# A change to a kernel

A Trainium2 kernel in Tile for eight cores. Each change is traced through the code before it is run; then its result is given, and at the end why.

## The inputs

From the reference program:

~~~python
kernel_name = 'mk_cond_seq_d2_seqx_r2_2882f8'
~~~

The reference program's inputs, by name, type and shape, before any split over the cores:

~~~text
x: bfloat16 [2, 2048, 512]
cond_1024: bfloat16 [2, 512]
L0_cond_w_scale: bfloat16 [512, 512]
L0_cond_w_offset: bfloat16 [512, 512]
L0_cond_wq: bfloat16 [512, 512]
L0_cond_wk: bfloat16 [512, 512]
L0_cond_wv: bfloat16 [512, 512]
L0_cond_wo: bfloat16 [512, 512]
L0_cond_mlp_ln_scale: bfloat16 [512]
L0_cond_w1: bfloat16 [512, 2048]
L0_cond_w2: bfloat16 [2048, 512]
L1_cond_attention_weights: bfloat16 [512, 16]
L1_cond_temperature: bfloat16 [1, 1, 16]
L1_cond_values: bfloat16 [512, 16, 64]
L1_cond_operator: bfloat16 [1024, 512]
L1_cond_ff1: bfloat16 [1024, 512]
L1_cond_ff1_bias: bfloat16 [1, 1, 512]
L1_cond_ff2: bfloat16 [512, 512]
L1_cond_ff2_bias: bfloat16 [1, 1, 512]
L1_cond_ln_gamma: bfloat16 [512]
L1_cond_ln_beta: bfloat16 [512]
~~~

## The kernel

This version passes the check below. Parts that the changes do not touch are left out, as marked.

~~~python
import numpy as np
import concourse.bass as bass
from concourse import mybir
dt = mybir.dt
F32, F16, BF16, I32 = dt.float32, dt.float16, dt.bfloat16, dt.int32
AF = mybir.ActivationFunctionType
ALU = mybir.AluOpType
AX = mybir.AxisListType
PSUM = bass.MemoryType.PSUM
GROUPS = [list(range(8))]
ET = mybir.EngineType
DELTA = 70.0
SUM_LIMIT = 1e32
QSCALE = float(1.0 / np.sqrt(512.0))
GELU_C = float(np.sqrt(2.0 / np.pi))
def input_shard_spec():
    b = ("core_a",)
    h = ("core_b", "hbm")
    return {
        "x": (b, None, None),
        "cond_1024": (b, None),
        "L0_cond_wq": (None, h),
        "L0_cond_wk": (None, h),
        "L0_cond_wv": (None, h),
        "L1_cond_operator": (("core_a", "core_b", "hbm"), None),
    }
def _tables():
# ... lines 28 to 32 left out
    cos = np.tile(np.repeat(np.cos(grid), 2, axis=0), (4, 1))
    sin = np.tile(np.repeat(np.sin(grid), 2, axis=0), (4, 1))
# ... lines 35 to 55 left out
class Timeline:
    def __init__(self):
        self.at = {}
    def add(self, base, steps):
        for off, f in steps:
            self.at.setdefault(base + off, []).append(f)
    def run(self, hs):
        for f in self.at.pop(hs, []):
            f()
    def rest(self):
        for hs in sorted(self.at):
            self.run(hs)
def kernel(tc, ins, outs):
    nc = tc.nc
    out = outs[0]
    V, S, G, T, SY = nc.vector, nc.scalar, nc.gpsimd, nc.tensor, nc.sync
# ... lines 72 to 75 left out
    with (
# ... lines 77 to 80 left out
        tc.tile_pool(name="ps_s", bufs=2, space=PSUM) as pss,
        tc.tile_pool(name="ps_y", bufs=1, space=PSUM) as psy,
        tc.tile_pool(name="ps_m", bufs=2, space=PSUM) as psm,
    ):
        def mps(dtype=F32):
            return psm.tile([128, 512], dtype, tag="m", name="m_ps")
        order = tc.manual_schedule(engines={ET.PE, ET.Activation, ET.DVE, ET.SP, ET.Pool})
        order.__enter__()
        xr = ins["x"][0].rearrange("(r c p) d -> c p r d", r=4, c=4, p=128)
        xall = ap.tile([128, 4, 4, 512], BF16, name="xall", tag="xt")
        xt = [xall[:, tb] for tb in range(4)]
        SY.dma_start(out=xt[0], in_=xr[0])
        wqkv = wp.tile([128, 4, 384], BF16, name="wqkv", tag="wqkv")
        condT = wp.tile([128, 4], BF16, name="condT")
        wso = wp.tile([128, 8, 512], BF16, name="wso", tag="wso")
        c16s = wp.tile([128, 512], F16, name="c16s")
        css = wp.tile([128, 2, 2048], F16, name="css", tag="cs")
        S.dma_start(out=condT[:], in_=ins["cond_1024"][0].rearrange("(t p) -> p t", p=128))
        S.dma_start(out=c16s[:], in_=c16_d[:])
        SY.dma_start(out=wso[:, 0:4, :], in_=ins["L0_cond_w_scale"].rearrange("(t p) n -> p t n", p=128))
        for i, n in enumerate(("k", "q", "v")):
            S.dma_start(out=wqkv[:, :, 128 * i:128 * i + 128],
                        in_=ins["L0_cond_w" + n].rearrange("(t p) n -> p t n", p=128))
# ... lines 104 to 111 left out
        def loadw(ap_, shape, name, tag=None, pieces=1):
            t = wp.tile(shape, BF16, name=name, **({"tag": tag} if tag else {}))
            src, n = ap_.rearrange("(t p) n -> p t n", p=128), shape[1] // pieces
            return t, [lambda i=i: G.dma_start(out=t[:, n * i:n * i + n], in_=src[:, n * i:n * i + n])
                       for i in range(pieces)]
        def small_loads():
            d = {}
            steps = []
            for key, src, shape, tag, pieces in (
                    ("wo", ins["L0_cond_wo"], [128, 4, 512], None, 1),
                    ("w1", ins["L0_cond_w1"], [128, 4, 2048], "w1", 4),
                    ("w2", ins["L0_cond_w2"], [128, 16, 512], "w2", 4),
                    ("aw", ins["L1_cond_attention_weights"], [128, 4, 16], None, 1),
                    ("ff2", ins["L1_cond_ff2"], [128, 4, 512], None, 1)):
                d[key], st = loadw(src, shape, key, tag, pieces)
                steps += st
            d["sels"] = wp.tile([16, 1024], F16, name="sels")
            steps.append(lambda: G.dma_start(out=d["sels"][:], in_=sel_d[:]))
            def colvec(ap1, n, name):
                t = wp.tile([128, n], BF16, name=name)
                f = wp.tile([128, n], F32, name=name + "f")
                steps.append(lambda: G.dma_start(out=t[:], in_=ap1.rearrange("(t p) -> p t", p=128)))
                casts.append(lambda: G.tensor_copy(out=f[:], in_=t[:]))
                return f
            casts = []
            d["lnsc"] = colvec(ins["L0_cond_mlp_ln_scale"], 4, "lnsc")
            d["f1b"] = colvec(ins["L1_cond_ff1_bias"][0, 0], 4, "f1b")
            tmpb = wp.tile([128, 16], BF16, name="tmpb")
            steps.append(lambda: G.dma_start(out=tmpb[:], in_=ins["L1_cond_temperature"][0].broadcast_to([128, 16])))
            d["temp"] = tmpb
            rows = wp.tile([128, 3, 512], BF16, name="rows", tag="wqkv")
            def rowvec(ap1, i):
                steps.append(lambda: G.dma_start(
                    out=rows[:, i, :], in_=ap1.rearrange("(o n) -> o n", o=1).broadcast_to([128, 512])))
                return rows[:, i, :]
            d["f2b"] = rowvec(ins["L1_cond_ff2_bias"][0, 0], 0)
            d["gam"] = rowvec(ins["L1_cond_ln_gamma"], 1)
            d["bet"] = rowvec(ins["L1_cond_ln_beta"], 2)
            return d, steps + casts
        def late_loads(d):
            st = []
            def piece(i):
                if i == 0:
                    d["ff1"], a = loadw(ins["L1_cond_ff1"], [128, 8, 512], "ff1", "wso", 2)
                    d["val"], b = loadw(ins["L1_cond_values"].rearrange("d h k -> d (h k)"), [128, 4, 1024], "val",
                                        "cs", 2)
                    st.extend(a + b)
                st[i]()
            return [lambda i=i: piece(i) for i in range(4)]
        def sp_loads(d):
            pid = SY.partition_id()
            d["xo"] = ap.tile([128, 4, 512], BF16, name="xo")
            SY.dma_start(out=d["xo"][:], in_=ins["x"][0, bass.ds((pid % 4) * 512, 512), :]
                         .rearrange("(t p) d -> p t d", p=128))
            d["pcs"] = wp.tile([128, 20], F32, name="pcs")
            SY.dma_start(out=d["pcs"][:], in_=pc_d[bass.ds(pid, 1)].rearrange("a p f -> (a p) f"))
            d["opT"] = wp.tile([128, 4, 128], BF16, name="opT")
            SY.dma_start_transpose(out=d["opT"][:], in_=ins["L1_cond_operator"][:, :])
        gb = (V.partition_id() // 4) * 4
        ones = wp.tile([128, 32], BF16, name="ones")
        V.memset(ones[:], 1.0)
        eps5 = wp.tile([128, 1], F32, name="eps5")
        V.memset(eps5[:], 1e-5)
        eps6 = wp.tile([128, 1], F32, name="eps6")
        V.memset(eps6[:], 1e-6)
        kp = ap.tile([128, 2, 2048], F16, name="kp", tag="kp")
        qpall = ap.tile([128, 4, 2, 512], F16, name="qpall")
        qp = [qpall[:, j] for j in range(4)]
        for i, t in enumerate((kp, qpall)):
            for hh in range(2):
                G.dma_start(out=t[64 * hh + 32:64 * hh + 64].rearrange("p a b -> p (a b)" if i == 0 else "p a b c -> p (a b c)"),
                            in_=pads_d[i])
        ysend = [ap.tile([128, 8, 128], F16, name=f"ysend{j}") for j in range(2)] * 2
        yrecv = [ap.tile([128, 8, 128], F16, name=f"yrecv{j}") for j in range(4)]
        v16 = ap.tile([128, 16, 128], BF16, name="v16")
        def rsqrt_newton(dst, var, n, eps, its=2, V=V):
            v = tp.tile([128, n], F32, name="nw_v")
            i = tp.tile([128, n], I32, name="nw_i")
            a = tp.tile([128, n], F32, name="nw_a")
            nc.vector.tensor_scalar(v[:], var, eps, None, op0=ALU.add)
            nc.vector.tensor_single_scalar(i[:], v[:].bitcast(I32), 1, op=ALU.logical_shift_right)
            nc.vector.tensor_scalar(dst.bitcast(I32), i[:], -1, 1597463007, op0=ALU.mult, op1=ALU.add)
            for _ in range(its):
                V.tensor_tensor(out=a[:], in0=dst, in1=dst, op=ALU.mult)
                V.tensor_tensor(out=a[:], in0=a[:], in1=v[:], op=ALU.mult)
                V.tensor_scalar(a[:], a[:], -0.5, 1.5, op0=ALU.mult, op1=ALU.add)
                V.tensor_tensor(out=dst, in0=dst, in1=a[:], op=ALU.mult)
        D = {}
        xn, xnT = {}, {}
        def ln_dve_stats(tb):
            st = tp.tile([128, 4, 6], F32, name="st")
            mv = tp.tile([128, 4, 2], F32, name="mv")
            rstd = tp.tile([128, 4], F32, name="rstd")
            def stat(t):
                V.bn_stats(out=st[:, t, :], in_=xt[tb][:, t, :])
                V.bn_aggr(out=mv[:, t, :], in_=st[:, t, :])
            def fin():
                rsqrt_newton(rstd[:], mv[:, :, 1], 4, 1e-5)
                xn[tb] = tp.tile([128, 4, 512], F16, name="xn", tag="g4")
            def apply(t):
                V.tensor_scalar(xn[tb][:, t, :], xt[tb][:, t, :], mv[:, t, 0:1], rstd[:, t:t + 1],
                                op0=ALU.subtract, op1=ALU.mult)
            return ([lambda t=t: stat(t) for t in range(4)] + [fin]
                    + [lambda t=t: apply(t) for t in range(4)])
        def ln_early(tb, n_dve):
            st = tp.tile([128, 4, 6], F32, name="st")
            mv = tp.tile([128, 4, 2], F32, name="mv")
            sx = tp.tile([128, 4], F32, name="sx")
            sxx = tp.tile([128, 4], F32, name="sxx")
            m2 = tp.tile([128, 4], F32, name="m2")
            rstd = tp.tile([128, 4], F32, name="rstd")
            nmr = tp.tile([128, 4], F32, name="nmr")
            def stat(t):
                if t < n_dve:
                    V.bn_stats(out=st[:, t, :], in_=xt[tb][:, t, :])
                    V.bn_aggr(out=mv[:, t, :], in_=st[:, t, :])
                    return
                junk = tp.tile([128, 512], BF16, name="junk", tag="h2")
                S.activation(junk[:], xt[tb][:, t, :], AF.Copy, accum_out=sx[:, t:t + 1])
                S.activation(junk[:], xt[tb][:, t, :], AF.Square, accum_out=sxx[:, t:t + 1])
            def fin():
                c = slice(n_dve, 4)
                V.tensor_scalar(mv[:, c, 0], sx[:, c], 1.0 / 512, None, op0=ALU.mult)
                V.tensor_tensor(out=m2[:, c], in0=mv[:, c, 0], in1=mv[:, c, 0], op=ALU.mult)
                V.scalar_tensor_tensor(out=mv[:, c, 1], in0=sxx[:, c], scalar=1.0 / 512, in1=m2[:, c],
                                       op0=ALU.mult, op1=ALU.subtract)
                S.activation(rstd[:], mv[:, :, 1], AF.Sqrt, bias=eps5[:])
                V.reciprocal(out=rstd[:], in_=rstd[:])
                V.scalar_tensor_tensor(out=nmr[:], in0=mv[:, :, 0], scalar=-1.0, in1=rstd[:], op0=ALU.mult, op1=ALU.mult)
                xn[tb] = tp.tile([128, 4, 512], F16, name="xn", tag="g4")
            def apply(t, act):
                if act:
                    S.activation(xn[tb][:, t, :], xt[tb][:, t, :], AF.Identity, scale=rstd[:, t:t + 1],
                                 bias=nmr[:, t:t + 1])
                else:
                    V.tensor_scalar(xn[tb][:, t, :], xt[tb][:, t, :], mv[:, t, 0:1], rstd[:, t:t + 1],
                                    op0=ALU.subtract, op1=ALU.mult)
            return stat, fin, apply
        def xbar(tb):
            xnT[tb] = tp.tile([128, 4, 512], F16, name="xnT")
            for t in range(4):
                SY.dma_start_transpose(out=xnT[tb][:, :, 128 * t:128 * t + 128], in_=xn[tb][:, t, :])
        warm = wp.tile([128, 1], F32, name="warm")
# ... lines 255 to 260 left out
        so = wp.tile([128, 8], F32, name="so")
        off16 = wp.tile([128, 4, 1], F16, name="off16")
        w16 = wp.tile([128, 4, 384], F16, name="w16")
        ob = wp.tile([128, 2], F32, name="ob")
        obv = wp.tile([128, 128], F32, name="obv")
        def cond_mm(i):
            for m in range(4):
                for k in range(4):
                    T.matmul(so_ps[:, 4 * i + m:4 * i + m + 1], lhsT=wso[:, 4 * i + k, 128 * m:128 * m + 128],
                             rhs=condT[:, k:k + 1], start=(k == 0), stop=(k == 3))
# ... lines 271 to 274 left out
        V.tensor_copy(out=so[:, 0:4], in_=so_ps[:, 0:4])
        for k in range(4):
            V.tensor_scalar(w16[:, k, :], wqkv[:, k, :], so[:, k:k + 1], None, op0=ALU.mult)
        xnT[0] = tp.tile([128, 4, 512], F16, name="xnT")
        for d in range(4):
            tps = psy.tile([128, 512], F16, name="t_ps", tag=("z_ps" if d % 2 else "y_ps"))
# ... lines 281 to 287 left out
        V.tensor_copy(out=off16[:, :, 0], in_=so_ps[:, 4:8])
# ... lines 289 to 296 left out
        V.tensor_copy(out=ob[:, 0:1], in_=ob_ps[:, 128:129])
        V.tensor_scalar(ob[:, 1:2], ob_ps[:, 129:130], QSCALE, None, op0=ALU.mult)
        V.tensor_copy(out=obv[:], in_=ob_ps[:, 0:128])
        def qkv(tb, early=False):
            blk = slice(512 * tb, 512 * tb + 512)
            raw = {}
            st = []
            def proj(i):
                ps = mps()
                for k in range(4):
                    T.matmul(ps[:], lhsT=w16[:, k, 128 * i:128 * i + 128], rhs=xnT[tb][:, k, :],
                             start=(k == 0), stop=(k == 3))
                raw[i] = tp.tile([128, 512], F16, name="raw", tag="u0")
                if early:
                    S.activation(raw[i][:], ps[:], AF.Identity, scale=QSCALE if i else 1.0, bias=ob[:, i:i + 1])
                else:
                    V.tensor_scalar(raw[i][:], ps[:], QSCALE if i else 1.0, ob[:, i:i + 1], op0=ALU.mult, op1=ALU.add)
            def rope(i):
                ps = mps()
                T.matmul(ps[:], lhsT=rot, rhs=raw[i][:], start=True, stop=True)
                t1 = tp.tile([128, 512], F16, name="t1", tag="u1")
                t2 = tp.tile([128, 512], F16, name="t2", tag="u2")
                (V if early else G).tensor_tensor(out=t1[:], in0=raw[i][:], in1=css[:, 0, blk], op=ALU.mult)
                V.tensor_tensor(out=t2[:], in0=ps[:], in1=css[:, 1, blk], op=ALU.mult)
                raw[i] = tp.tile([128, 512], F16, name="kq", tag="kq")
                V.tensor_tensor(out=raw[i][:], in0=t1[:], in1=t2[:], op=ALU.add)
            def pad(i, h):
                hh, p = h % 2, h // 2
                if i:
                    G.tensor_copy(out=qp[tb][64 * hh:64 * hh + 32, p, :], in_=raw[i][32 * h:32 * h + 32, :])
                else:
                    G.tensor_copy(out=kp[64 * hh:64 * hh + 32, p, blk], in_=raw[i][32 * h:32 * h + 32, :])
            vps = {}
            def vproj(t0):
                if t0 == 0:
                    vps[0] = mps()
                for t in (t0, t0 + 1):
                    for k in range(4):
                        T.matmul(vps[0][:, 128 * t:128 * t + 128], lhsT=xnT[tb][:, k, 128 * t:128 * t + 128],
                                 rhs=w16[:, k, 256:384], start=(k == 0), stop=(k == 3))
            def vout():
                V.tensor_tensor(out=v16[:, 4 * tb:4 * tb + 4, :], in0=vps[0][:].rearrange("p (a b) -> p a b", a=4),
                                in1=obv[:].rearrange("p (o b) -> p o b", o=1).broadcast_to([128, 4, 128]), op=ALU.add)
            def pads(i):
                for h in range(4):
                    if early and h < 3:
                        hh, p = h % 2, h // 2
                        dst = qp[tb][64 * hh:64 * hh + 32, p, :] if i else kp[64 * hh:64 * hh + 32, p, blk]
                        if h == 2 and i:
                            S.copy(dst, raw[i][32 * h:32 * h + 32, :])
                        else:
                            V.tensor_copy(out=dst, in_=raw[i][32 * h:32 * h + 32, :])
                    else:
                        pad(i, h)
            return [(0, lambda: proj(0)), (1, lambda: proj(1)), (2, lambda: rope(0)), (3, lambda: rope(1)),
                    (3, lambda: pads(0)), (4, lambda: vproj(0)), (5, lambda: vproj(2)), (5, vout), (5, lambda: pads(1))
                    ] if not early else [(0, lambda: proj(0)), (0, lambda: proj(1)), (0, lambda: rope(0)),
                                         (0, lambda: pads(0)), (0, lambda: rope(1)), (0, lambda: pads(1)),
                                         (0, lambda: vproj(0)), (0, lambda: vproj(2)), (0, vout)]
        def rowmax(j):
            mx = tp.tile([128, 4, 4], F32, name="mx")
            cn = tp.tile([128, 4, 4], F16, name="cn")
            def one(r, h):
                ps = mps()
                hh, p = h % 2, h // 2
                T.matmul(ps[:], lhsT=qp[j][64 * hh:64 * hh + 64, p, 128 * r:128 * r + 128],
                         rhs=kp[64 * hh:64 * hh + 64, p, 0:512], start=True, stop=True)
                V.reduce_max(mx[:, r, h:h + 1], ps[:], axis=AX.X)
            def fin():
                if j == 0:
                    cz = tp.tile([128, 4, 4, 32], F16, name="cz", tag="x1")
                    G.memset(cz[:], 0.0)
                    V.tensor_scalar(cz[:, :, :, 0], mx[:], -1.0, -DELTA, op0=ALU.mult, op1=ALU.add)
                    ps = mps()
                    for r in range(4):
                        T.matmul(ps[:, 128 * r:128 * r + 128], lhsT=cz[:, r].rearrange("p a b -> p (a b)"), rhs=ident,
                                 start=True, stop=True)
                    for h in range(4):
                        hh, p = h % 2, h // 2
                        (S.copy if p else V.tensor_copy)(qp[0][64 * hh + 32:64 * hh + 33, p, :], ps[32 * h:32 * h + 1, :])
                    return
                V.tensor_scalar(cn[:], mx[:], -1.0, -DELTA, op0=ALU.mult, op1=ALU.add)
                ps = mps()
                for r in range(4):
                    T.matmul(ps[0:4, 128 * r:128 * r + 128], lhsT=cn[:, r, :], rhs=ident, start=True, stop=True)
                crow = tp.tile([4, 512], F16, name="crow", tag="h2T")
                V.tensor_copy(out=crow[:], in_=ps[0:4, :])
                for h in range(4):
                    hh, p = h % 2, h // 2
                    SY.dma_start(out=qp[j][64 * hh + 32:64 * hh + 33, p, :], in_=crow[h:h + 1, :])
            return [lambda r=r, h=h: one(r, h) for h in range(4) for r in range(4)] + [fin]
        for _, f in qkv(0, early=True):
            f()
        for t in range(4):
            stat1(t)
        rm = rowmax(0)
        for f in rm[:8]:
            f()
        fin1()
        for t in range(4):
            apply1(t, True)
        xbar(1)
        for f in rm[8:]:
            f()
        S.activation(warm[:], eps5[:], AF.Exp)
        pts, ysum = {}, {}
        def scores(j, kt, p):
            if p == 0:
                pts[j, kt] = ptp.tile([128, 4, 512], BF16, name="pt")
            ps = pss.tile([128, 1024], F32, tag="s", name="s_ps")
            for hh in range(2):
                T.matmul(ps[:, 512 * hh:512 * hh + 512], lhsT=kp[64 * hh:64 * hh + 64, p, 128 * kt:128 * kt + 128],
                         rhs=qp[j][64 * hh:64 * hh + 64, p, :], start=True, stop=True)
            S.activation(pts[j, kt][:, 2 * p:2 * p + 2, :].rearrange("p a b -> p (a b)"), ps[:], AF.Exp)
        def pv(j, kt, which):
            if kt == 0 and which == 0:
                ysum[j] = (psy.tile([128, 512], F32, name="y_ps"), psy.tile([128, 512], F32, name="z_ps"))
            acc = ysum[j][which]
            for h in range(4):
                T.matmul(acc[32 * h:32 * h + 32, :], lhsT=(ones[:] if which else v16[:, kt, 32 * h:32 * h + 32]),
                         rhs=pts[j, kt][:, h, :], start=(kt == 0), stop=(kt == 15), tile_position=(0, 32 * h))
        st_ = {}
        def true_max_block(j):
            mxa = tp.tile([128, 4, 4, 2], F32, name="mxa")
            mxt = tp.tile([128, 4, 4], F32, name="mxt")
            cz = tp.tile([128, 4, 4, 32], F16, name="czf", tag="x1")
            for h in range(4):
                hh, p = h % 2, h // 2
                V.memset(qp[j][64 * hh + 32:64 * hh + 33, p, :], 0.0)
            w = pss.tile([128, 1024], F32, tag="s", name="w_ps")
            acc = pss.tile([128, 1024], F32, tag="s", name="acc_ps")
            for h in range(4):
                hh, p = h % 2, h // 2
                for r in range(4):
                    for c in range(2):
                        for i in range(2):
                            n = 1024 * c + 512 * i
                            T.matmul(w[:, 512 * i:512 * i + 512], lhsT=qp[j][64 * hh:64 * hh + 64, p, 128 * r:128 * r + 128],
                                     rhs=kp[64 * hh:64 * hh + 64, p, n:n + 512], start=True, stop=True)
                        V.reduce_max(mxa[:, r, h, c:c + 1], w[:], axis=AX.X)
            V.reduce_max(mxt[:].rearrange("p a b -> p (a b)"), mxa[:].rearrange("p a b c -> p (a b) c"), axis=AX.X)
            V.memset(cz[:], 0.0)
            V.tensor_scalar(cz[:, :, :, 0], mxt[:], -1.0, None, op0=ALU.mult)
            for r in range(4):
                T.matmul(w[:, 128 * r:128 * r + 128], lhsT=cz[:, r].rearrange("p a b -> p (a b)"), rhs=ident,
                         start=True, stop=True)
            for h in range(4):
                hh, p = h % 2, h // 2
                V.tensor_copy(out=qp[j][64 * hh + 32:64 * hh + 33, p, :], in_=w[32 * h:32 * h + 1, 0:512])
            pt = ptp.tile([128, 4, 512], BF16, name="pt")
            for kt in range(16):
                for p in range(2):
                    for hh in range(2):
                        T.matmul(w[:, 512 * hh:512 * hh + 512], lhsT=kp[64 * hh:64 * hh + 64, p, 128 * kt:128 * kt + 128],
                                 rhs=qp[j][64 * hh:64 * hh + 64, p, :], start=True, stop=True)
                    S.activation(pt[:, 2 * p:2 * p + 2, :].rearrange("p a b -> p (a b)"), w[:], AF.Exp)
                for which in range(2):
                    for h in range(4):
                        T.matmul(acc[32 * h:32 * h + 32, 512 * which:512 * which + 512],
                                 lhsT=(ones[:] if which else v16[:, kt, 32 * h:32 * h + 32]),
                                 rhs=pt[:, h, :], start=(kt == 0), stop=(kt == 15), tile_position=(0, 32 * h))
            rf = tp.tile([128, 512], F32, name="rf", tag="x1f")
            V.reciprocal(out=rf[:], in_=acc[:, 512:1024])
            V.tensor_tensor(out=ysend[j][:, bass.ds(gb, 4), :], in0=acc[:, 0:512].rearrange("p (a b) -> p a b", a=4),
                            in1=rf[:].rearrange("p (a b) -> p a b", a=4), op=ALU.mult)
        def norm(j, last=False):
            y_ps, z_ps = ysum[j]
            rs = tp.tile([128, 512], F32, name="rs", tag="rs")
            ys = tp.tile([128, 512], F32, name="ys", tag="rs")
            bad = tp.tile([1, 1], I32, name="bad")
            def range_check(src):
                sm = tp.tile([128, 1], F32, name="sm")
                okb = tp.tile([128, 1], BF16, name="okb")
                V.reduce_max(sm[:], src[:], axis=AX.X)
                V.tensor_scalar(okb[:], sm[:], SUM_LIMIT, None, op0=ALU.is_le)
                ps = mps()
                T.matmul(ps[0:1, 0:1], lhsT=okb[:], rhs=ones[:, 0:1], start=True, stop=True)
                V.tensor_scalar(bad[:], ps[0:1, 0:1], 127.5, None, op0=ALU.is_lt)
            def redo_if_bad():
                fl = nc.values_load(bad[0:1, 0:1], engines=[ET.PE, ET.Activation, ET.DVE], min_val=0, max_val=1)
                with tc.If(fl > 0):
                    true_max_block(j)
            def take():
                V.tensor_copy(out=rs[:], in_=z_ps[:])
                V.tensor_copy(out=ys[:], in_=y_ps[:])
                range_check(rs)
            def piece(r):
                c = slice(128 * r, 128 * r + 128)
                V.reciprocal(out=rs[:, c], in_=rs[:, c])
            def scale(src):
                V.tensor_tensor(out=ysend[j][:, bass.ds(gb, 4), :], in0=src[:].rearrange("p (a b) -> p a b", a=4),
                                in1=rs[:].rearrange("p (a b) -> p a b", a=4), op=ALU.mult)
            if last:
                range_check(z_ps)
                V.reciprocal(out=rs[:], in_=z_ps[:])
                scale(y_ps)
                redo_if_bad()
                send(j)
                return []
            take()
            return [(r, lambda r=r: piece(r)) for r in range(4)] + [(4, lambda: scale(ys)), (4, redo_if_bad),
                                                                    (4, lambda: send(j))]
        def send(j):
            inc = cc.remote_dma_broadcast_einops(yrecv[j][:], ysend[j][:], remote_sem=cc.sems[j],
                                                 rearrange="R p S f -> S p R f")
            cc.wait_inc(cc.sems[j], inc, acquire=[yrecv[j][:]])
        x2b = ap.tile([128, 4, 512], BF16, name="x2b")
        x2T = ap.tile([128, 4, 512], BF16, name="x2T")
        att = ap.tile([128, 4, 16], F32, name="att")
        amax = ap.tile([16, 4], F32, name="amax")
        stat = ap.tile([128, 20], F32, name="stat")
        x2f = ap.tile([128, 4, 512], F16, name="x2f")
        def mlp(j, last):
            L = {}
            def s_wo():
                yT = tp.tile([128, 4, 128], F16, name="yT", tag="yT")
                V.tensor_copy(out=yT[:], in_=yrecv[j][:, bass.ds(gb, 4), :])
                ps = mps()
                for g in range(4):
                    T.matmul(ps[:], lhsT=yT[:, g, :], rhs=D["wo"][:, g, :], start=(g == 0), stop=(g == 3))
                L["x1"] = tp.tile([128, 512], F32, name="x1", tag="x1")
                V.tensor_tensor(out=L["x1"][:], in0=ps[:], in1=D["xo"][:, j, :], op=ALU.add)
            def s_ln():
                x1 = L["x1"]
                st2 = tp.tile([128, 6], F32, name="st2")
                mv2 = tp.tile([128, 2], F32, name="mv2")
                V.bn_stats(out=st2[:], in_=x1[:])
                V.bn_aggr(out=mv2[:], in_=st2[:])
                rstd2 = tp.tile([128, 1], F32, name="rstd2")
                if last:
                    S.activation(rstd2[:], mv2[:, 1:2], AF.Sqrt, bias=eps5[:])
                    V.reciprocal(out=rstd2[:], in_=rstd2[:])
                else:
                    rsqrt_newton(rstd2[:], mv2[:, 1:2], 1, 1e-5, V=G)
                L["mv"], L["rstd"] = mv2, rstd2
            def s_h2():
                x1, mv2, rstd2 = L["x1"], L["mv"], L["rstd"]
                L["x1f"] = tp.tile([128, 512], F32, name="x1f", tag="x1f")
                G.tensor_tensor(out=L["x1f"][:], in0=x1[:], in1=D["f2b"], op=ALU.add)
                L["h2"] = tp.tile([128, 512], F16, name="h2", tag="h2")
                V.tensor_scalar(L["h2"][:], x1[:], mv2[:, 0:1], rstd2[:], op0=ALU.subtract, op1=ALU.mult)
            def s_tr():
                tps = mps(F16)
                for d in range(4):
                    T.transpose(tps[:, 128 * d:128 * d + 128], L["h2"][:, 128 * d:128 * d + 128], ident)
                L["h2T"] = tp.tile([128, 4, 128], F16, name="h2T", tag="h2T")
                for d in range(4):
                    V.tensor_scalar(L["h2T"][:, d, :], tps[:, 128 * d:128 * d + 128], D["lnsc"][:, d:d + 1], None,
                                    op0=ALU.mult)
                L["gT"] = tp.tile([128, 16, 128], BF16, name="gT", tag="g4")
                if not last:
                    L["ub"] = tp.tile([128, 2048], F16, name="ub", tag="xnT")
            def s_w1(f4, half):
# ... lines 550 to 557 left out
                if half == 0:
                    return
                dst = L["gT"][:, 4 * f4:4 * f4 + 4, :].rearrange("p a b -> p (a b)")
                if last:
                    S.activation(dst, ps[:], AF.Gelu_apprx_tanh)
                    return
                V.tensor_copy(out=L["ub"][:, 512 * f4:512 * f4 + 512], in_=ps[:])
            def s_gelu():
                S.activation(L["gT"][:].rearrange("p a b -> p (a b)"), L["ub"][:], AF.Gelu_apprx_tanh)
            def s_w2(f4):
                if f4 == 0:
                    L["o"] = mps()
                for f in range(4 * f4, 4 * f4 + 4):
                    T.matmul(L["o"][:], lhsT=L["gT"][:, f, :], rhs=D["w2"][:, f, :], start=(f == 0), stop=(f == 15))
            def s_x2():
                V.tensor_tensor(out=x2b[:, j, :], in0=L["o"][:], in1=L["x1"][:], op=ALU.add)
            def s_x2f():
                V.tensor_tensor(out=x2f[:, j, :], in0=L["o"][:], in1=L["x1f"][:], op=ALU.add)
            def s_x2t():
                tps = mps(BF16)
                for d in range(4):
                    T.transpose(tps[:, 128 * d:128 * d + 128], x2b[:, j, 128 * d:128 * d + 128], identb[:])
                V.tensor_copy(out=x2T[:, :, 128 * j:128 * j + 128], in_=tps[:].rearrange("p (a b) -> p a b", a=4))
            def s_cum():
                ps = mps()
                for d in range(4):
                    o = ps[:, 128 * d:128 * d + 128]
                    for i in range(j + 1):
                        T.matmul(o, lhsT=x2b[:, i, 128 * d:128 * d + 128],
                                 rhs=tri[:, 0:128] if i == j else tri[:, 128:256], start=(i == 0), stop=(i == j))
                L["cx"] = tp.tile([128, 4, 128], BF16, name="cx", tag="yT")
                cxf = L["cx"][:].rearrange("p a b -> p (a b)")
                (S.copy if last else V.tensor_copy)(cxf, ps[:])
                if last:
                    V.tensor_copy(out=stat[:, 0:4], in_=ps[:].rearrange("p (a b) -> p a b", a=4)[:, :, 127])
            def s_val(m0):
                ps = mps()
                for m in range(4):
                    for d in range(4):
                        T.matmul(ps[:, 128 * m:128 * m + 128],
                                 lhsT=D["val"][:, d, 128 * (m0 + m):128 * (m0 + m) + 128],
                                 rhs=L["cx"][:, d, :], start=(d == 0), stop=(d == 3))
                dst = cum[m0 // 4][:, :, 128 * j:128 * j + 128]
                src = ps[:].rearrange("p (a b) -> p a b", a=4)
                if last and m0:
                    S.copy(dst, src)
                else:
                    V.tensor_copy(out=dst, in_=src)
            def s_att():
                ps = mps()
                for d in range(4):
                    T.matmul(ps[0:16, 0:128], lhsT=D["aw"][:, d, :], rhs=x2T[:, d, 128 * j:128 * j + 128],
                             start=(d == 0), stop=(d == 3))
                for d in range(4):
                    T.matmul(ps[:, 128:144], lhsT=x2T[:, d, 128 * j:128 * j + 128], rhs=D["aw"][:, d, :],
                             start=(d == 0), stop=(d == 3))
                V.reduce_max(amax[:, j:j + 1], ps[0:16, 0:128], axis=AX.X)
                V.tensor_copy(out=att[:, j, :], in_=ps[:, 128:144])
            def s_stat():
                am = tp.tile([16, 1], F32, name="am")
                V.reduce_max(am[:], amax[:], axis=AX.X)
                am2 = tp.tile([16, 16], F32, name="am2")
                V.tensor_scalar(am2[:], ident[0:16, 0:16], am[:], None, op0=ALU.mult)
                ps = mps()
                T.matmul(ps[:, 0:16], lhsT=ones32[0:16, :], rhs=am2[:], start=True, stop=True)
                V.tensor_copy(out=stat[:, 4:20], in_=ps[:, 0:16])
                inc = cc.remote_dma_broadcast_einops(stats[:], stat[:], remote_sem=cc.sems[4], repeat="R p f -> S p R f")
                cc.wait_inc(cc.sems[4], inc, acquire=[stats[:]])
            def s_w1f(f4):
                s_w1(f4, 0)
                s_w1(f4, 1)
            if last:
                steps = [s_wo, s_ln, s_h2, s_tr] + [lambda f4=f4: s_w1f(f4) for f4 in range(4)]
                steps += [lambda: S.activation(warm[:], eps5[:], AF.Exp)]
                steps += [lambda f4=f4: s_w2(f4) for f4 in range(4)]
                return steps + [s_x2, s_x2t, s_cum, s_att, s_stat, s_x2f, lambda: s_val(0), lambda: s_val(4)]
            if j == 2:
                off = (0, 1, 4, 5, 7, 8, 9, 10, 12, 14, 15, 16, 17, 18, 18, 19, 19, 20, 21, 21)
            else:
                off = (0, 1, 5, 6, 8, 10, 12, 14, 16, 18, 20, 22, 24, 26, 26, 27, 28, 29, 30, 31)
            steps = [s_wo, s_ln, s_h2, s_tr] + [lambda f4=f4: s_w1f(f4) for f4 in range(4)] + [s_gelu]
            steps += [lambda f4=f4: s_w2(f4) for f4 in range(4)]
            steps += [s_x2, s_x2f, s_x2t, s_cum, lambda: s_val(0), lambda: s_val(4), s_att]
            return list(zip(off, steps))
        identb = wp.tile([128, 128], BF16, name="identb")
        G.tensor_copy(out=identb[:], in_=ident)
        cumt = ap.tile([128, 8, 512], F32, name="cumt", tag="xt")
        cum = [cumt[:, 0:4], cumt[:, 4:8]]
        for j in range(2):
            G.memset(ysend[j][:], 0.0)
        stats = ap.tile([128, 8, 20], F32, name="stats")
        ones32 = wp.tile([16, 128], F32, name="ones32")
        V.memset(ones32[:], 1.0)
        wof = ap.tile([128, 8, 512], BF16, name="wof")
        wofm = tp.tile([128, 512], BF16, name="wofm", tag="u0")
        f1c = wp.tile([128, 4], F32, name="f1c")
        def fuse_w(part):
            ps = mps()
            if part == 0:
                for k in range(4):
                    T.matmul(ps[:], lhsT=D["opT"][:, k, :], rhs=D["ff1"][:, 4 + k, :], start=(k == 0), stop=(k == 3))
                V.tensor_copy(out=wofm[:], in_=ps[:])
            else:
                for m in range(4):
                    for k in range(4):
                        T.matmul(ps[:, m:m + 1], lhsT=D["ff1"][:, 4 + k, 128 * m:128 * m + 128],
                                 rhs=condT[:, k:k + 1], start=(k == 0), stop=(k == 3))
                V.tensor_tensor(out=f1c[:], in0=ps[:, 0:4], in1=D["f1b"][:], op=ALU.add)
        line = Timeline()
        line.add(0, qkv(1))
        l2, l3 = ln_dve_stats(2), ln_dve_stats(3)
        line.add(0, [(i // 2, f) for i, f in enumerate(l2)] + [(4, lambda: xbar(2))])
        line.add(5, [(i // 2, f) for i, f in enumerate(l3)] + [(4, lambda: xbar(3))])
        line.add(8, qkv(2))
        line.add(15, qkv(3))
        line.add(10, [(i, f) for i, f in enumerate(rowmax(1))])
        def open_coll():
            st_["coll"] = tc.collective(replica_groups=GROUPS, sems=6,
                                        shared_outs=[y[:] for y in yrecv] + [stats[:], wof[:]])
            return st_["coll"].__enter__()
        def fuse_send():
            fuse_w(0)
            inc = cc.remote_dma_broadcast_einops(wof[:], wofm[:], remote_sem=cc.sems[5], repeat="R p f -> S p R f")
            cc.wait_inc(cc.sems[5], inc, acquire=[wof[:]])
            fuse_w(1)
        line.add(10, [(0, lambda: sp_loads(D))])
        dl, steps = small_loads()
        D.update(dl)
        line.add(4, list(enumerate(steps)))
        line.add(25, list(enumerate(late_loads(D))))
        for hs in range(128):
            j, kt, p = hs // 32, (hs % 32) // 2, hs % 2
            if hs == 30:
                cc = open_coll()
            if hs == 44:
                fuse_send()
            scores(j, kt, p)
            if hs >= 3 and p == 1:
                n = (hs - 3) // 2
                pv(n // 16, n % 16, 0)
                pv(n // 16, n % 16, 1)
            if hs >= 32 and hs % 32 == 1:
                line.add(hs + 1, norm(j - 1))
                line.add(hs + (11 if j < 3 else 9), mlp(j - 1, False))
                if j < 3:
                    line.add(hs + 2, [(i + i // 2, f) for i, f in enumerate(rowmax(j + 1))])
            line.run(hs)
        for which in range(2):
            pv(3, 15, which)
        norm(3, True)
        line.rest()
        for f in mlp(3, True):
            f()
        st_["coll"].__exit__(None, None, None)
        fps = [pss.tile([128, 1024], F32, tag="s", name="f_ps") for _ in range(2)]
        fm = [fps[m // 2][:, 512 * (m % 2):512 * (m % 2) + 512] for m in range(4)]
        for m in range(4):
            for k in range(4):
                T.matmul(fm[m], lhsT=D["ff1"][:, k, 128 * m:128 * m + 128], rhs=x2T[:, k, :], start=(k == 0), stop=False)
        pcs = D["pcs"]
        gm8 = tp.tile([128, 8, 16], F32, name="gm8")
        V.tensor_tensor(out=gm8[:], in0=stats[:, :, 4:20],
                        in1=pcs[:, 12:20].rearrange("p (r o) -> p r o", o=1).broadcast_to([128, 8, 16]), op=ALU.add)
        gm = tp.tile([128, 16], F32, name="gm")
        V.reduce_max(gm[:], gm8[:].rearrange("p r h -> p h r"), axis=AX.X)
        def rowb(t2d):
            return t2d.rearrange("p (o h) -> p o h", o=1).broadcast_to([128, 4, 16])
        e = tp.tile([128, 4, 16], F32, name="e")
        V.tensor_tensor(out=e[:], in0=att[:], in1=rowb(gm[:]), op=ALU.subtract)
        V.tensor_tensor(out=e[:], in0=e[:], in1=rowb(D["temp"][:]), op=ALU.mult)
        S.activation(e[:], e[:], AF.Exp)
        pm = tp.tile([128, 4, 8], F32, name="pm")
        V.tensor_tensor(out=pm[:], in0=stats[:, :, 0:4].rearrange("p r d -> p d r"),
                        in1=pcs[:, 4:12].rearrange("p (o r) -> p o r", o=1).broadcast_to([128, 4, 8]), op=ALU.mult)
        pref = tp.tile([128, 4], F32, name="pref")
        V.reduce_sum(pref[:], pm[:], axis=AX.X)
        pp = tp.tile([128, 4, 2], BF16, name="pp")
        V.tensor_copy(out=pp[:, :, 0], in_=pref[:])
        V.tensor_tensor(out=pp[:, :, 1], in0=pref[:], in1=pp[:, :, 0], op=ALU.subtract)
# ... lines 737 to 741 left out
        den = tp.tile([128, 4, 16], F32, name="den")
        V.tensor_tensor(out=den[:], in0=e[:], in1=pcs[:, 0:4].rearrange("p (t o) -> p t o", o=1).broadcast_to([128, 4, 16]),
                        op=ALU.mult)
        V.tensor_scalar(den[:], den[:], 1e-30, None, op0=ALU.add)
        V.reciprocal(out=den[:], in_=den[:])
        rat = tp.tile([128, 4, 16], BF16, name="rat")
        V.tensor_tensor(out=rat[:], in0=e[:], in1=den[:], op=ALU.mult)
# ... lines 749 to 751 left out
        ratT = tp.tile([16, 512], BF16, name="ratT", tag="u0")
        V.tensor_copy(out=ratT[:], in_=rt_ps[0:16, :])
        pcol = tp.tile([128, 8], F32, name="pcol")
        V.reduce_sum(pcol[:], pv_ps[:, 0:16].rearrange("p (m o) -> p m o", o=2), axis=AX.X)
        ao = wp.tile([128, 8, 512], BF16, name="ao", tag="cs")
        rps = {}
        def ratio_b(m):
            rps[m] = mps()
            T.matmul(rps[m][:], lhsT=D["sels"][:, 128 * m:128 * m + 128], rhs=ratT[:], start=True, stop=True)
            V.scalar_tensor_tensor(out=ao[:, m, :], in0=cum[m // 4][:, m % 4, :], scalar=pcol[:, m:m + 1], in1=rps[m][:],
                                   op0=ALU.add, op1=ALU.mult)
        ratio_b(0)
        ratio_b(1)
        for k in range(8):
            if k < 6:
                ratio_b(k + 2)
            for m in range(4):
                T.matmul(fm[m], lhsT=wof[:, k, 128 * m:128 * m + 128], rhs=ao[:, k, :], start=False, stop=(k == 7))
        rT = ap.tile([128, 4, 512], BF16, name="rT", tag="kp")
        for m in range(4):
            if m % 2:
                V.tensor_scalar(rT[:, m, :], fm[m], f1c[:, m:m + 1], 0.0, op0=ALU.add, op1=ALU.max)
            else:
                S.activation(rT[:, m, :], fm[m], AF.Relu, bias=f1c[:, m:m + 1])
        ov = out.rearrange("b (r t p) d -> p (b r) t d", r=4, t=4, p=128)
        fall2 = [wp.tile([128, 2, 8, 512], BF16, name=f"fall{i}", tag=f"w{i + 1}") for i in range(2)]
        falls = [fall2[t // 2][:, t % 2] for t in range(4)]
        with tc.collective(replica_groups=GROUPS, sems=4, shared_outs=[f[:] for f in fall2]) as c2:
            Z = {}
            def stage_a(t):
                ps = (psy.tile([128, 512], F32, name="o_ps", tag=("y_ps" if t % 2 else "z_ps")) if t < 2 else mps())
                for k in range(4):
                    T.matmul(ps[:], lhsT=rT[:, k, 128 * t:128 * t + 128], rhs=D["ff2"][:, k, :], start=(k == 0), stop=False)
                T.matmul(ps[:], lhsT=ident, rhs=x2f[:, t, :], start=False, stop=True)
                st3 = tp.tile([128, 6], F32, name="st3")
                mv3 = tp.tile([128, 2], F32, name="mv3")
                rstd3 = tp.tile([128, 1], F32, name="rstd3")
                V.bn_stats(out=st3[:], in_=ps[:])
                V.bn_aggr(out=mv3[:], in_=st3[:])
                S.activation(rstd3[:], mv3[:, 1:2], AF.Sqrt, bias=eps6[:])
                Z[t] = ps, mv3, rstd3
            def stage_b(t):
                ps, mv3, rstd3 = Z[t]
                nmr3 = tp.tile([128, 1], F32, name="nmr3")
                V.reciprocal(out=rstd3[:], in_=rstd3[:])
                V.scalar_tensor_tensor(out=nmr3[:], in0=mv3[:, 0:1], scalar=-1.0, in1=rstd3[:], op0=ALU.mult, op1=ALU.mult)
                xh = tp.tile([128, 512], F16, name="xh", tag="u2")
                S.activation(xh[:], ps[:], AF.Identity, scale=rstd3[:], bias=nmr3[:])
                Z[t] = xh
            def stage_c(t):
                xh = Z[t]
                V.tensor_tensor(out=xh[:], in0=xh[:], in1=D["gam"], op=ALU.mult)
                fin = tp.tile([128, 512], BF16, name="fin", tag="u1")
                V.tensor_tensor(out=fin[:], in0=xh[:], in1=D["bet"], op=ALU.add)
                inc = c2.remote_dma_broadcast_einops(falls[t], fin[:], remote_sem=c2.sems[t], repeat="R p f -> S p R f")
                c2.wait_inc(c2.sems[t], inc, acquire=[falls[t]])
# ... lines 808 to 825 left out
~~~

## The check

Each version is built for the chip and then run in the instruction-level simulator with its race detector on. The run must end, and the outputs must be finite and agree with the reference within bounds. A version can fail by a data race, a semaphore race, a deadlock, NaN or inf, wrong values, a read of memory that it has not written, or a refusal by the build. The simulator fills memory that was never written with NaN and refuses most reads of bytes that still belong to an earlier tile. Tile gives a tile its slot at its first write; tiles of one tag take their slots in the order in which the code first writes them, while other ready work may be reordered; a deadlock over slots is found when the kernel is built. The race detector takes semaphore waits and drains, with what follows from them, as order. Queue order serves between TensorE's matmuls and transposes, except in the row-tile case below; on another engine it does not order a compute instruction's write after an earlier compute instruction's read, whatever the distance. It also counts as data races, when nothing orders them, two engines on one PSUM bank and 32-partition quadrant, reads included; two matmuls from different row tiles of one tiling mode into one bank and quadrant; and two Pool instructions in which different Q7 cores both read or both write the same 16 partitions, the cores being counted from each operand's start partition. A wait on an engine's compute instruction covers its earlier compute instructions. Most reads of SBUF or PSUM bytes last written under another tensor's name are refused, padding included.

## Change 1, to the kernel above

~~~diff
--- before.py
+++ after.py
@@ -147,7 +147,7 @@
             d["f2b"] = rowvec(ins["L1_cond_ff2_bias"][0, 0], 0)
             d["gam"] = rowvec(ins["L1_cond_ln_gamma"], 1)
             d["bet"] = rowvec(ins["L1_cond_ln_beta"], 2)
-            return d, steps + casts
+            return d, steps, casts
         def late_loads(d):
             st = []
             def piece(i):
@@ -356,6 +356,9 @@
         def rowmax(j):
             mx = tp.tile([128, 4, 4], F32, name="mx")
             cn = tp.tile([128, 4, 4], F16, name="cn")
+            if j == 0:
+                cz = tp.tile([128, 4, 4, 32], F16, name="cz", tag="x1")
+                G.memset(cz[:], 0.0)
             def one(r, h):
                 ps = mps()
                 hh, p = h % 2, h // 2
@@ -364,8 +367,6 @@
                 V.reduce_max(mx[:, r, h:h + 1], ps[:], axis=AX.X)
             def fin():
                 if j == 0:
-                    cz = tp.tile([128, 4, 4, 32], F16, name="cz", tag="x1")
-                    G.memset(cz[:], 0.0)
                     V.tensor_scalar(cz[:, :, :, 0], mx[:], -1.0, -DELTA, op0=ALU.mult, op1=ALU.add)
                     ps = mps()
                     for r in range(4):
@@ -387,9 +388,13 @@
             return [lambda r=r, h=h: one(r, h) for h in range(4) for r in range(4)] + [fin]
         for _, f in qkv(0, early=True):
             f()
+        rm = rowmax(0)
+        dl, steps, casts = small_loads()
+        D.update(dl)
+        for f in steps:
+            f()
         for t in range(4):
             stat1(t)
-        rm = rowmax(0)
         for f in rm[:8]:
             f()
         fin1()
@@ -416,7 +421,7 @@
                 T.matmul(acc[32 * h:32 * h + 32, :], lhsT=(ones[:] if which else v16[:, kt, 32 * h:32 * h + 32]),
                          rhs=pts[j, kt][:, h, :], start=(kt == 0), stop=(kt == 15), tile_position=(0, 32 * h))
         st_ = {}
-        def true_max_block(j):
+        def true_max_block(j, rs, ys):
             mxa = tp.tile([128, 4, 4, 2], F32, name="mxa")
             mxt = tp.tile([128, 4, 4], F32, name="mxt")
             cz = tp.tile([128, 4, 4, 32], F16, name="czf", tag="x1")
@@ -424,7 +429,7 @@
                 hh, p = h % 2, h // 2
                 V.memset(qp[j][64 * hh + 32:64 * hh + 33, p, :], 0.0)
             w = pss.tile([128, 1024], F32, tag="s", name="w_ps")
-            acc = pss.tile([128, 1024], F32, tag="s", name="acc_ps")
+            acc = ysum[j]
             for h in range(4):
                 hh, p = h % 2, h // 2
                 for r in range(4):
@@ -452,50 +457,41 @@
                     S.activation(pt[:, 2 * p:2 * p + 2, :].rearrange("p a b -> p (a b)"), w[:], AF.Exp)
                 for which in range(2):
                     for h in range(4):
-                        T.matmul(acc[32 * h:32 * h + 32, 512 * which:512 * which + 512],
+                        T.matmul(acc[which][32 * h:32 * h + 32, :],
                                  lhsT=(ones[:] if which else v16[:, kt, 32 * h:32 * h + 32]),
                                  rhs=pt[:, h, :], start=(kt == 0), stop=(kt == 15), tile_position=(0, 32 * h))
-            rf = tp.tile([128, 512], F32, name="rf", tag="x1f")
-            V.reciprocal(out=rf[:], in_=acc[:, 512:1024])
-            V.tensor_tensor(out=ysend[j][:, bass.ds(gb, 4), :], in0=acc[:, 0:512].rearrange("p (a b) -> p a b", a=4),
-                            in1=rf[:].rearrange("p (a b) -> p a b", a=4), op=ALU.mult)
+            V.tensor_copy(out=rs[:], in_=acc[1][:])
+            V.tensor_copy(out=ys[:], in_=acc[0][:])
         def norm(j, last=False):
             y_ps, z_ps = ysum[j]
             rs = tp.tile([128, 512], F32, name="rs", tag="rs")
             ys = tp.tile([128, 512], F32, name="ys", tag="rs")
             bad = tp.tile([1, 1], I32, name="bad")
-            def range_check(src):
+            okb = tp.tile([128, 1], BF16, name="okb")
+            def take():
                 sm = tp.tile([128, 1], F32, name="sm")
-                okb = tp.tile([128, 1], BF16, name="okb")
-                V.reduce_max(sm[:], src[:], axis=AX.X)
+                V.reduce_max(sm[:], z_ps[:], axis=AX.X)
                 V.tensor_scalar(okb[:], sm[:], SUM_LIMIT, None, op0=ALU.is_le)
+                (S.copy if last else V.tensor_copy)(rs[:], z_ps[:])
+            def flag():
                 ps = mps()
                 T.matmul(ps[0:1, 0:1], lhsT=okb[:], rhs=ones[:, 0:1], start=True, stop=True)
                 V.tensor_scalar(bad[:], ps[0:1, 0:1], 127.5, None, op0=ALU.is_lt)
+                (S.copy if last else V.tensor_copy)(ys[:], y_ps[:])
             def redo_if_bad():
-                fl = nc.values_load(bad[0:1, 0:1], engines=[ET.PE, ET.Activation, ET.DVE], min_val=0, max_val=1)
+                fl = nc.values_load(bad[0:1, 0:1], engines=[ET.PE, ET.Activation, ET.DVE], min_val=0, max_val=1,
+                                    skip_runtime_bounds_check_because="the result of a comparison is 0 or 1")
                 with tc.If(fl > 0):
-                    true_max_block(j)
-            def take():
-                V.tensor_copy(out=rs[:], in_=z_ps[:])
-                V.tensor_copy(out=ys[:], in_=y_ps[:])
-                range_check(rs)
+                    true_max_block(j, rs, ys)
             def piece(r):
                 c = slice(128 * r, 128 * r + 128)
                 V.reciprocal(out=rs[:, c], in_=rs[:, c])
-            def scale(src):
-                V.tensor_tensor(out=ysend[j][:, bass.ds(gb, 4), :], in0=src[:].rearrange("p (a b) -> p a b", a=4),
+            def scale():
+                V.tensor_tensor(out=ysend[j][:, bass.ds(gb, 4), :], in0=ys[:].rearrange("p (a b) -> p a b", a=4),
                                 in1=rs[:].rearrange("p (a b) -> p a b", a=4), op=ALU.mult)
-            if last:
-                range_check(z_ps)
-                V.reciprocal(out=rs[:], in_=z_ps[:])
-                scale(y_ps)
-                redo_if_bad()
-                send(j)
-                return []
             take()
-            return [(r, lambda r=r: piece(r)) for r in range(4)] + [(4, lambda: scale(ys)), (4, redo_if_bad),
-                                                                    (4, lambda: send(j))]
+            return [(0, flag), (1, redo_if_bad)] + [(2 + r, lambda r=r: piece(r)) for r in range(4)] + [
+                (6, scale), (6, lambda: send(j))]
         def send(j):
             inc = cc.remote_dma_broadcast_einops(yrecv[j][:], ysend[j][:], remote_sem=cc.sems[j],
                                                  rearrange="R p S f -> S p R f")
@@ -634,7 +630,7 @@
             if j == 2:
                 off = (0, 1, 4, 5, 7, 8, 9, 10, 12, 14, 15, 16, 17, 18, 18, 19, 19, 20, 21, 21)
             else:
-                off = (0, 1, 5, 6, 8, 10, 12, 14, 16, 18, 20, 22, 24, 26, 26, 27, 28, 29, 30, 31)
+                off = (0, 1, 5, 6, 7, 9, 11, 13, 15, 24, 26, 28, 30, 31, 31, 32, 33, 34, 35, 36)
             steps = [s_wo, s_ln, s_h2, s_tr] + [lambda f4=f4: s_w1f(f4) for f4 in range(4)] + [s_gelu]
             steps += [lambda f4=f4: s_w2(f4) for f4 in range(4)]
             steps += [s_x2, s_x2f, s_x2t, s_cum, lambda: s_val(0), lambda: s_val(4), s_att]
@@ -670,7 +666,7 @@
         line.add(5, [(i // 2, f) for i, f in enumerate(l3)] + [(4, lambda: xbar(3))])
         line.add(8, qkv(2))
         line.add(15, qkv(3))
-        line.add(10, [(i, f) for i, f in enumerate(rowmax(1))])
+        line.add(12, [(i, f) for i, f in enumerate(rowmax(1))])
         def open_coll():
             st_["coll"] = tc.collective(replica_groups=GROUPS, sems=6,
                                         shared_outs=[y[:] for y in yrecv] + [stats[:], wof[:]])
@@ -681,9 +677,7 @@
             cc.wait_inc(cc.sems[5], inc, acquire=[wof[:]])
             fuse_w(1)
         line.add(10, [(0, lambda: sp_loads(D))])
-        dl, steps = small_loads()
-        D.update(dl)
-        line.add(4, list(enumerate(steps)))
+        line.add(2, [(0, f) for f in casts])
         line.add(25, list(enumerate(late_loads(D))))
         for hs in range(128):
             j, kt, p = hs // 32, (hs % 32) // 2, hs % 2
@@ -692,19 +686,22 @@
             if hs == 44:
                 fuse_send()
             scores(j, kt, p)
+            if hs % 32 == 3:
+                line.run(hs)
             if hs >= 3 and p == 1:
                 n = (hs - 3) // 2
                 pv(n // 16, n % 16, 0)
                 pv(n // 16, n % 16, 1)
             if hs >= 32 and hs % 32 == 1:
                 line.add(hs + 1, norm(j - 1))
-                line.add(hs + (11 if j < 3 else 9), mlp(j - 1, False))
+                line.add(hs + (12 if j < 3 else 10), mlp(j - 1, False))
                 if j < 3:
-                    line.add(hs + 2, [(i + i // 2, f) for i, f in enumerate(rowmax(j + 1))])
+                    line.add(hs + 4, [(i + i // 2, f) for i, f in enumerate(rowmax(j + 1))])
             line.run(hs)
         for which in range(2):
             pv(3, 15, which)
-        norm(3, True)
+        for _, f in norm(3, True):
+            f()
         line.rest()
         for f in mlp(3, True):
             f()
~~~

### Trace

**Step 1, hunks in order.**
- `small_loads` returns `steps` and `casts` apart.
- `rowmax`: `cz` (tag "x1") and its `G.memset` move from `fin` to the call, for j == 0 only.
- `small_loads()` and all of its G DMAs now come right after `qkv(0, early=True)`. `rows` (tag "wqkv") and the w1, w2 tiles are thus written earlier.
- `true_max_block` takes `rs, ys`, accumulates in `ysum[j]` instead of an "s" slot, and copies into `rs`, `ys`. `rf` is gone.
- `norm`: `take`, `flag`, `redo_if_bad`, pieces, `scale`, `send`, at offsets 0 to 6. `values_load` gets a skip argument.
- `off` for mlp 0 and 1 changes; w2 now starts at 24.
- `rowmax(1)` moves from base 10 to 12; casts go to half-step 2.
- `line.run(hs)` also runs before `pv` when hs % 32 == 3. mlp bases are +12/+10, rowmax base is hs + 4, and the last norm runs its own list.

**Step 2, early loads.** Does `rows` overwrite `wqkv` before its last reader? The printed reader is `V.tensor_scalar(w16[:, k, :], wqkv[:, k, :], ...)`, ahead of `qkv(0)`; lines 289-296 are left out but also stand before the new site. `rows` is first written after them in code, and Tile makes it wait for the release. Those readers need nothing from the later G queue. w1 and w2 have no other printed holder until `fall2`. Lines 104-111 and 255-260 are left out.

**Step 3, casts.** `G.tensor_copy(out=f[:], in_=t[:])` at hs = 2 reads a tile that its own DMA wrote. First uses are `D["lnsc"]` in `s_tr` (hs 51) and `D["f1b"]` in `fuse_w(1)` (hs 44). Both come later.

**Step 4, cz.** `G.memset(cz[:], 0.0)` writes all 512 columns, then V writes column 0 of each 32, then PE reads. Each is a tracked dependency. For j > 0, `fin` never reaches the name `cz`. GpSimd writing SBUF is legal.

**Step 5, Y and Z banks in the redo.** psy has bufs=1, so does `pv(1, 0)` take the bank before the redo has used it?
- hs = 33: `pv` has n = 15, the last of j = 0. `norm(0)` is called, and `take()` reads z_ps.
- hs = 34: `flag` makes `bad` and copies y_ps to `ys`.
- hs = 35: `scores(1,1,1)`, then the early `line.run(35)` executes the redo, and only then `pv` with n = 16, which is j = 1, kt = 0 and allocates new y_ps and z_ps.

The early run at hs % 32 == 3 closes it. The second `line.run` finds an empty list because `run` pops. The same holds at 67 and 99. At hs = 3 the early run just puts qkv(1) work before `pv(0,0)`. For j = 3 the whole list follows the last `pv`.

**Step 6, the If body.** It uses PE, Activation and DVE, the three engines in `values_load`. `w` takes one "s" slot of two, less than before. `pt`: at hs = 35 pts (1,0) and (1,1) live, plus `pt`, makes three. The old redo at hs = 38 held kt 2 and 3 plus `pt`, also three. Matmuls into `acc[which]` follow the reads in `take` and `flag`; the first has `start=(kt == 0)`, and each head goes to its own quadrant. Afterwards V copies both banks into full `rs` and `ys`. Pieces run at hs 36 to 39, after the redo, so the reciprocal takes the corrected sums. Scale and send are at 40.

**Step 7, engines on one bank.** With `last`, `S.copy(rs, z_ps)` follows `V.reduce_max` on the same bank. The Trainium skill says two engines on one bank and quadrant collide, reads included. Both are accesses of one PSUM tile, and Tile serializes same-bank pairs of two engines within a tensor. Closed, as for `S.copy(ys, y_ps)`.

**Step 8, the "m" slots (two).** `L["o"]` is held from the first w2 step to `s_x2f`.
- mlp(0), base 45: 69 to 76. Others there are single `rowmax` blocks, each released at once.
- mlp(1), base 77: 101 to 108. `s_wo` of mlp(2) at 107 takes the second slot and frees it.
- mlp(2), base 107: 121 to 124, with mlp(1) ended at 113.

The flag banks fall at 34, 66 and 98, and for the last norm after the loop, outside these spans. `rowmax(1)` at 12 to 28 meets `vps` of qkv(2) (12-13) and qkv(3) (19-20): one each. `fuse_send` at 44 comes before any span of `L["o"]`.

**Step 9, overlap of mlp(1) and mlp(2).** `x1` of mlp(1) is read at 77 + 31 = 108 by `s_x2`, yet `s_wo` of mlp(2) writes a new `x1` at 97 + 10 = 107. With one slot V would wait for its own later instruction. How many slots has tp? Its line is left out. `rs` and `ys` share tag "rs" and both live until `scale`, and `raw[0]`, `raw[1]` share "u0" before either rope, with no bufs on the tile calls, so tp has at least two. Is the slot for the new `x1` free, given `czf` at 99? `czf` lives only inside the redo. With slots handed out from a free pool, it uses the one that `x1(1)` does not hold and gives it back. A strict rotation would put x1(2) back on the slot of x1(1). The old code held `L["o"]` over 62 to 70 while `norm(1)` and several rowmax blocks took "m" tiles, which a strict rotation of two would have blocked. So the pool hands out what is free.

**Step 10, the other tags in that overlap.** `x1f(2)` at 111 follows the last read of `x1f(1)` at 108. `yT(2)` is used up at 107, before `cx(1)` at 110. `gT(1)` is last read at 107; `gT(2)` is written by `gelu` at 119. `ub(2)` comes at 114, after `ub(1)` is read at 92. `h2T(1)` is read to 90, and crow(3) comes at 93 with two slots.

**Step 11, order of values.** mlp(0) needs `yrecv[0]`: send at 40, `s_wo` at 45. For j = 2: send 104, `s_wo` 107. `s_cum(2)` at 125 reads x2b 0 to 2, whose last is written at 124. The fins of rowmax are at 28, 61 and 93, before scores at 32, 64 and 96. `s_att(2)` at 128 runs in `line.rest()`, before `mlp(3)` reads `amax`. ysend[0] is rewritten at 104, long after its send at 40, and Tile tracks that.

**Step 12, weighing.** No fault was followed to a failure. The riskiest new access is the redo's write into `ysum[j]`, closed by the early `line.run(hs)`; next is the double `x1` at 107/108, closed by the two slots that `rs` and `ys` prove. What remains open is the left-out pool line and the early burst of G DMAs. The forecast is that the version passes.

Verdict before the run: it passes the check (chance of passing: 82 in 100).

### Result

The version passed the check.

## Why change 1 passed

A near version deadlocked:

~~~text
concourse.bass_interp.DeadlockException: Deadlock detected!
Tile y_ps_1099 (needed by I-1101, InstMatmult from kernel.py::421) is waiting for a slot of tag 'y_ps' (without tag= or offset=, a tile's tag is its name) of pool 'ps_y' (bufs=1); all of that tag's slots are held by y_ps_548.
If the tiles on a line above must be live at the same time, raise bufs= for their tag or give some of them another tag.
Core 0, ins I-1102, InstMatmult from kernel.py::421 deadlocked waiting for instruction I-1101, InstMatmult from kernel.py::421 to start in instruction I-1102
[cut]
~~~

From that version to this one:

~~~diff
--- before.py
+++ after.py
@@ -687,4 +687,6 @@
                 fuse_send()
             scores(j, kt, p)
+            if hs % 32 == 3:
+                line.run(hs)
             if hs >= 3 and p == 1:
                 n = (hs - 3) // 2
~~~

The risk lies in `ps_y`, which has bufs=1 for both "y_ps" and "z_ps". `norm(0)` is queued at hs = 33; its `redo_if_bad` has offset 1 on base 34, so it runs at hs = 35. That redo now accumulates in `ysum[j]`, the old banks. At the same hs = 35, `pv` is called with n = 16, which is j = 1, kt = 0, and it makes and first writes new y_ps and z_ps tiles.

`if hs % 32 == 3: line.run(hs)` puts the redo's matmuls and its two copies into `rs` and `ys` before that first write in code, so the old tiles can be released and the new ones get the slots. The second `line.run(hs)` finds nothing, since `run` pops the list. The same holds at 67 and 99.

The near version differs only in lacking those two lines. There `pv(1, 0, ...)` comes first and the redo still uses the old bank afterwards. Its message says just that: `y_ps_1099` waits for a slot of tag 'y_ps' (bufs=1) held by `y_ps_548`; by the code these are likely the tiles of j = 1 and j = 0. The matmul waits for a release that depends on later code in the same manual order.

On a chip. No chip run of this version is shown, and a pass in the simulator leaves that open.

The trace in hindsight. Step 5 decided it: it put the redo at hs 35, before `pv` with n = 16, and named the early `line.run(35)`. Its hs values agree with the code. Its "just puts qkv(1) work" at hs = 3 leaves out two `apply` steps of `ln_dve_stats(2)`, which the early run also puts before `pv(0,0)`; they use no PSUM bank.

Step 8 is false in "121 to 124" for mlp(2)'s hold of `L["o"]`: it should end at 125 (107 + 18), where `s_x2f` runs. The other two spans, 69 to 76 and 101 to 108, agree with offsets 24 and 31. mlp(2)'s `s_wo` at 107 still finds the second slot.

Step 11 is false in "`s_cum(2)` at 125" and "written at 124": `s_cum` has offset 19, so it runs at 126, and `s_x2` has offset 18, so the last x2b is written at 125. The order it claims still holds.

Step 9 rested on the left-out tp line and on an inference about free slots; the pass settles that x1 at 107/108 does not deadlock. Step 2 rested partly on left-out lines.

To carry over. When a late consumer is moved to read or rewrite a PSUM tile of a bufs=1 tag, find the half-step where the next tile of that tag is first written and check that the last use stands before it in code order, arms of an If included.
